# A change to a kernel

A Trainium2 kernel in Tile for eight cores. Each change is traced through the code before it is run; then its result is given, and at the end why.

## The inputs

From the reference program:

~~~python
kernel_name = 'mk_prb_d1_jaxref_r8_880fde'
_drawn_inputs = setup_float32
def setup_float32(seed: int=0):
    np.random.seed(seed)
    _w = jnp.asarray
    def _L0_attn_setup():
        import jax, jax.numpy as jnp
        import numpy as np
        N_HEADS = 16
        D_HEAD = 128
        D_MODEL = 256
        MAXLEN = 256
        key = jax.random.key(0)
        ks = jax.random.split(key, 9)
        b, t = (2, 256)
        hd = N_HEADS * D_HEAD
        init = 0.02
        return {'x': jax.random.normal(ks[0], (b, t, D_MODEL), dtype=jnp.float32), 'Wq': jax.random.normal(ks[1], (D_MODEL, hd), dtype=jnp.float32) * init, 'bq': jnp.zeros((hd,), dtype=jnp.float32), 'Wk': jax.random.normal(ks[2], (D_MODEL, hd), dtype=jnp.float32) * init, 'bk': jnp.zeros((hd,), dtype=jnp.float32), 'Wv': jax.random.normal(ks[3], (D_MODEL, hd), dtype=jnp.float32) * init, 'bv': jnp.zeros((hd,), dtype=jnp.float32), 'Wo': jax.random.normal(ks[4], (hd, D_MODEL), dtype=jnp.float32) * init, 'bo': jnp.zeros((D_MODEL,), dtype=jnp.float32)}
    _L0_attn_in = _L0_attn_setup()
    def _L0_ffn_setup():
        import jax, jax.numpy as jnp
        import numpy as np
        TOPK = 6
        CAP = 128
        ROUTE_SCALE = 1.0
        key = jax.random.key(0)
        k = jax.random.split(key, 6)
        B, T, C = (2, 256, 256)
        E, H, HS = (64, 32, 64)
        std = 0.01
        return {'x': jax.random.normal(k[0], (B, T, C), jnp.float32), 'w_gate': jax.random.normal(k[1], (C, E), jnp.float32) * std, 'w_shared_up': jax.random.normal(k[2], (C, 2 * HS), jnp.float32) * std, 'w_shared_down': jax.random.normal(k[3], (HS, C), jnp.float32) * std, 'w_up': jax.random.normal(k[4], (E, C, 2 * H), jnp.float32) * std, 'w_down': jax.random.normal(k[5], (E, H, C), jnp.float32) * std}
    _L0_ffn_in = _L0_ffn_setup()
    _d = {'L0_attn_x': _L0_attn_in['x'], 'L0_attn_Wq': _L0_attn_in['Wq'], 'L0_attn_bq': _L0_attn_in['bq'], 'L0_attn_Wk': _L0_attn_in['Wk'], 'L0_attn_bk': _L0_attn_in['bk'], 'L0_attn_Wv': _L0_attn_in['Wv'], 'L0_attn_bv': _L0_attn_in['bv'], 'L0_attn_Wo': _L0_attn_in['Wo'], 'L0_attn_bo': _L0_attn_in['bo'], 'L0_ffn_w_gate': _L0_ffn_in['w_gate'], 'L0_ffn_w_shared_up': _L0_ffn_in['w_shared_up'], 'L0_ffn_w_shared_down': _L0_ffn_in['w_shared_down'], 'L0_ffn_w_up': _L0_ffn_in['w_up'], 'L0_ffn_w_down': _L0_ffn_in['w_down']}
    _x0 = _d['L0_attn_x']
    _d['L0_attn_x'] = jax.random.normal(jax.random.fold_in(jax.random.key(0), 1), (4, 1024, 256), dtype=_x0.dtype)
    del _x0
    return _d
def setup_float32(seed=0):
    import zlib
    import numpy as np
    out = dict(_drawn_inputs(seed))
    spreads = {'L0_attn_bq': (0.0, 0.8),
     'L0_attn_bk': (0.0, 0.8),
     'L0_attn_bv': (0.0, 0.1),
     'L0_attn_bo': (0.0, 0.1)}
    factors = {'L0_attn_Wq': 8.0,
     'L0_attn_Wk': 8.0,
     'L0_ffn_w_gate': 8.0,
     'L0_ffn_w_shared_up': 8.0,
     'L0_ffn_w_shared_down': 8.0,
     'L0_ffn_w_up': 8.0,
     'L0_ffn_w_down': 8.0}
    for name, (base, spread) in spreads.items():
        noise = np.random.default_rng([zlib.crc32(name.encode()), seed]).standard_normal(out[name].shape)
        drawn = base * np.exp(spread * noise) if base else spread * noise
        out[name] = jnp.asarray(drawn.astype(out[name].dtype))
    for name, factor in factors.items():
        out[name] = (out[name] * factor).astype(out[name].dtype)
    return out
def setup_inputs():
    return {k: jnp.asarray(v).astype(jnp.bfloat16) for k, v in setup_float32(0).items()}
~~~

## The kernel

This version passes the check below.

~~~python
import numpy as np
import concourse.bass as bass
from concourse import mybir
F32 = mybir.dt.float32
BF = mybir.dt.bfloat16
I32 = mybir.dt.int32
AF = mybir.ActivationFunctionType
ALU = mybir.AluOpType
AX = mybir.AxisListType
def input_shard_spec():
    e8 = ("core_a", "core_b", "hbm")
    return {
        "L0_attn_x": (("core_a", "core_b"), None, None),
        "L0_attn_Wk": (None, "hbm"),
        "L0_attn_bk": ("hbm",),
        "L0_attn_Wv": (None, "hbm"),
        "L0_attn_bv": ("hbm",),
        "L0_attn_Wo": ("hbm", None),
        "L0_ffn_w_up": (e8, None, None),
        "L0_ffn_w_down": (e8, None, None),
    }
def kernel(tc, ins, outs):
    nc = tc.nc
    with tc.sbuf_pool(name="c", bufs=1) as cp, tc.sbuf_pool(name="w", bufs=2) as wp, \
            tc.psum_pool(name="pb", bufs=2) as pb, tc.psum_pool(name="po", bufs=2) as po, \
            tc.psum_pool(name="p1", bufs=1) as p1:
        wrecv = cp.tile([128, 8, 32], BF, name="wrecv")
        precv = cp.tile([128, 8, 32], BF, name="precv")
        evs = [cp.tile([128, 8, 512], BF, name=f"ev{c}") for c in range(4)]
        bsr = cp.tile([128, 8, 1024], BF, name="bsr")
        moe_all = nc.dram_tensor("moe_all", [8192, 256], BF)
        xn_all = nc.dram_tensor("xn_all", [4096, 256], BF)
        with tc.collective(replica_groups=[list(range(8))], sems=10,
                           shared_outs=[wrecv[:], precv[:], moe_all[:, :], xn_all[:, :], bsr[:]] + [e[:] for e in evs]) as cc, \
                tc.manual_schedule():
            body(tc, nc, cc, ins, outs, cp, wp, pb, po, p1, wrecv, precv, evs, bsr, moe_all, xn_all)
def body(tc, nc, cc, ins, outs, cp, wp, pb, po, p1, wrecv, precv, evs, bsr, moe_all, xn_all):
    out = outs[0]
    x, Wq, bq, Wk, bk, Wv, bv, Wo, bo, wg, wsu, wsd, wup, wdn = [ins[k] for k in (
        "L0_attn_x", "L0_attn_Wq", "L0_attn_bq", "L0_attn_Wk", "L0_attn_bk", "L0_attn_Wv", "L0_attn_bv",
        "L0_attn_Wo", "L0_attn_bo", "L0_ffn_w_gate", "L0_ffn_w_shared_up", "L0_ffn_w_shared_down",
        "L0_ffn_w_up", "L0_ffn_w_down")]
    V, S, T, G = nc.vector, nc.scalar, nc.tensor, nc.gpsimd
    of = out[:, :, :].rearrange("b t c -> (b t) c")
    xf = x[0]
    SC = 1.0 / float(np.sqrt(np.float32(128)))
    sems = list(cc.sems)
    xb = cp.tile([128, 8, 256], BF, name="xb")
    nc.sync.dma_start(out=xb[:, 0:4], in_=xf[0:512, :].rearrange("(n p) c -> p n c", p=128))
    nc.scalar.dma_start(out=xb[:, 4:8], in_=xf[512:1024, :].rearrange("(n p) c -> p n c", p=128))
    S.preload_act_table_set("natural_log_exp_and_others")
    pid = nc.partition_id()
    half = pid % 2
    xo = cp.tile([128, 4, 256], BF, name="xo")
    nc.sync.dma_start(out=xo[:], in_=xf[bass.ds(half * 512, 512), :].rearrange("(n p) c -> p n c", p=128))
    wqv = cp.tile([128, 6144], BF, name="wqv")
    Wq_s = wqv[:, 0:4096].rearrange("p (k n) -> p k n", k=2)
    Wv_s = wqv[:, 4096:6144].rearrange("p (k n) -> p k n", k=2)
    nc.scalar.dma_start(out=Wv_s, in_=Wv[:, :].rearrange("(k p) n -> p k n", p=128))
    wg_s = cp.tile([128, 2, 64], BF, name="wg_s")
    nc.sync.dma_start(out=wg_s[:], in_=wg[:, :].rearrange("(k p) n -> p k n", p=128))
    bk_s = cp.tile([128, 8], BF, name="bk_s")
    nc.sync.dma_start(out=bk_s[:], in_=bk[:].rearrange("(j p) -> p j", p=128), allow_slow_non_contiguous=True)
    Wk_s = cp.tile([128, 2, 1024], BF, name="Wk_s")
    nc.sync.dma_start(out=Wk_s[:], in_=Wk[:, :].rearrange("(k p) n -> p k n", p=128))
    bq_s = cp.tile([128, 16], BF, name="bq_s")
    nc.sync.dma_start(out=bq_s[:], in_=bq[:].rearrange("(j p) -> p j", p=128), allow_slow_non_contiguous=True)
    for i in range(2):
        nc.sync.dma_start(out=Wq_s[:, :, 1024 * i:1024 * i + 1024], in_=Wq[:, 1024 * i:1024 * i + 1024].rearrange("(k p) n -> p k n", p=128))
    wsu_s = cp.tile([128, 2, 128], BF, name="wsu_s")
    nc.sync.dma_start(out=wsu_s[:], in_=wsu[:, :].rearrange("(k p) n -> p k n", p=128))
    wsd_s = cp.tile([64, 256], BF, name="wsd_s")
    nc.sync.dma_start(out=wsd_s[:], in_=wsd[:, :])
    wup_s = cp.tile([128, 2, 8, 64], BF, name="wup_s")
    for k in range(2):
        nc.sync.dma_start(out=wup_s[:, k], in_=wup[:, k * 128:(k + 1) * 128, :].rearrange("e p h -> p e h"))
    wdz = cp.tile([128, 4, 2, 256], BF, name="wdz")
    bv_s = cp.tile([128, 8], BF, name="bv_s")
    nc.sync.dma_start(out=bv_s[:], in_=bv[:].rearrange("(j p) -> p j", p=128), allow_slow_non_contiguous=True)
    bo_s = cp.tile([1, 256], BF, name="bo_s")
    nc.sync.dma_start(out=bo_s[:], in_=bo[:].rearrange("(o p) -> o p", o=1))
    Wo_s = cp.tile([128, 8, 256], BF, name="Wo_s")
    nc.sync.dma_start(out=Wo_s[:], in_=Wo[:, :].rearrange("(h p) n -> p h n", p=128))
    ones_b = cp.tile([128, 256], BF, name="ones_b")
    V.memset(ones_b[:], 1.0)
    eps = cp.tile([128, 1], F32, name="eps")
    V.memset(eps[:], 1e-5)
    onef = cp.tile([128, 1], F32, name="onef")
    V.memset(onef[:], 1.0)
    one1 = cp.tile([1, 128], BF, name="one1")
    V.memset(one1[:], 1.0)
    bt = cp.tile([128, 4, 32], BF, name="bt")
    V.memset(bt[:], 0.0)
    seg = cp.tile([128, 8, 32], BF, name="seg")
    V.memset(seg[:], 1.0)
    V.memset(seg[:, :, 0:1], 0.0)
    blk = cp.tile([128, 2, 4], BF, name="blk")
    V.memset(blk[:], 0.0)
    for e in range(4):
        V.memset(blk[32 * e:32 * e + 32, 0, e:e + 1], 1.0)
    ident = cp.tile([128, 128], BF, name="ident")
    G.affine_select(ident[:], ones_b[:, 0:128], pattern=[[-1, 128]], compare_op=ALU.is_equal, fill=0.0, base=0, channel_multiplier=1)
    ustr = cp.tile([128, 128], BF, name="ustr")
    G.affine_select(ustr[:], ones_b[:, 0:128], pattern=[[1, 128]], compare_op=ALU.is_gt, fill=0.0, base=0, channel_multiplier=-1)
    tri2 = cp.tile([128, 2, 128], BF, name="tri2")
    G.affine_select(tri2[:], ones_b[:].rearrange("p (a t) -> p a t", a=2), pattern=[[0, 2], [1, 128]], compare_op=ALU.is_ge, fill=0.0, base=0, channel_multiplier=-1)
    uinc = tri2[:, 0]
    iof = cp.tile([128, 128], BF, name="iof")
    G.iota(iof[:], pattern=[[1, 128]], base=0, channel_multiplier=0, allow_small_or_imprecise_dtypes=True)
    iop = cp.tile([128, 1], F32, name="iop")
    G.iota(iop[:], pattern=[[0, 1]], base=0, channel_multiplier=1, allow_small_or_imprecise_dtypes=True)
    i4 = cp.tile([128, 32, 4], F32, name="i4")
    G.iota(i4[:], pattern=[[4, 32], [1, 4]], base=0, channel_multiplier=0, allow_small_or_imprecise_dtypes=True)
    rowid = cp.tile([128, 8, 2, 4], F32, name="rowid")
    G.iota(rowid[:], pattern=[[1024, 8], [512, 2], [1, 4]], base=1, channel_multiplier=0, allow_small_or_imprecise_dtypes=True)
    vv = cp.tile([128, 8, 8, 130], BF, name="vv")
    G.memset(vv[:, :, :, 128:130], 1.0)
    G.memset(wdz[:], 0.0)
    basep = cp.tile([128, 8, 256], BF, name="basep")
    G.memset(basep[:], 0.0)
    wdn_v = wdn[:, :, :].rearrange("(g e) h d -> e h g d", e=4)
    for e in range(4):
        nc.sync.dma_start(out=wdz[32 * e:32 * e + 32, e], in_=wdn_v[e])
    warm = p1.tile([128, 512], F32, name="warm", tag="y")
    for i in range(14):
        T.matmul(warm[:, 0:256], lhsT=ones_b[:, 0:128], rhs=ones_b[:], start=True, stop=True)
    mvb = cp.tile([128, 8, 2], F32, name="mvb")
    rsb = cp.tile([128, 8], F32, name="rsb")
    nmr = cp.tile([128, 8], F32, name="nmr")
    xnT = cp.tile([128, 2, 1024], BF, name="xnT")
    xoT = cp.tile([128, 2, 512], BF, name="xoT")
    st = cp.tile([128, 8, 6], F32, name="st")
    def rstd(dst, var):
        S.activation(dst, var, AF.Ln, bias=eps[:, 0:1])
        S.activation(dst, dst, AF.Exp, scale=-0.5)
    def norm_v(i):
        V.tensor_scalar(xb[:, i], xb[:, i], mvb[:, i, 0:1], rsb[:, i:i + 1], op0=ALU.subtract, op1=ALU.mult)
    def norm_s(i):
        S.activation(xb[:, i], xb[:, i], AF.Identity, scale=rsb[:, i:i + 1], bias=nmr[:, i:i + 1])
    def transp4(src, i0):
        pt = pb.tile([128, 2, 4, 128], BF, name="pt", tag="big")
        for a in range(4):
            for k in range(2):
                T.transpose(pt[:, k, a], src[:, i0 + a, k * 128:(k + 1) * 128], ident[:])
        return pt
    def half_ln(g):
        sl = slice(4 * g, 4 * g + 4)
        rstd(rsb[:, sl], mvb[:, sl, 1])
    def half_norm(g):
        sl = slice(4 * g, 4 * g + 4)
        V.scalar_tensor_tensor(nmr[:, sl], mvb[:, sl, 0], -1.0, rsb[:, sl], op0=ALU.mult, op1=ALU.mult)
        norm_v(4 * g)
        norm_v(4 * g + 1)
        norm_s(4 * g + 2)
        norm_s(4 * g + 3)
        pt = transp4(xb, 4 * g)
        V.tensor_copy(xnT[:, 1, 512 * g:512 * g + 512], pt[:, 1].rearrange("p a t -> p (a t)"))
        S.activation(xnT[:, 0, 512 * g:512 * g + 512], pt[:, 0].rearrange("p a t -> p (a t)"), AF.Copy)
    for i in range(4):
        V.bn_stats(st[:, i], xb[:, i])
    for i in range(4):
        V.bn_aggr(mvb[:, i], st[:, i])
    half_ln(0)
    for i in range(4, 6):
        V.bn_stats(st[:, i], xb[:, i])
    half_norm(0)
    for i in range(6, 8):
        V.bn_stats(st[:, i], xb[:, i])
    for i in range(4, 8):
        V.bn_aggr(mvb[:, i], st[:, i])
    half_ln(1)
    kT = cp.tile([128, 8, 1024], BF, name="kT")
    qT = cp.tile([128, 8, 64, 16], BF, name="qT")
    bkf = cp.tile([128, 8], F32, name="bkf")
    bqf = cp.tile([128, 16], F32, name="bqf")
    xnoT = cp.tile([128, 2, 512], BF, name="xnoT")
    def projV(i, eng):
        q = pb.tile([128, 8, 128], F32, name="q", tag="big")
        for k in range(2):
            for c in range(2):
                T.matmul(q[:, 4 * c:4 * c + 4].rearrange("p h d -> p (h d)"), lhsT=xnT[:, k, i * 128:(i + 1) * 128], rhs=Wv_s[:, k, c * 512:(c + 1) * 512], start=k == 0, stop=k == 1)
        if eng is S:
            S.activation(vv[:, i, :, 0:128], q[:], AF.Copy)
        else:
            V.tensor_copy(vv[:, i, :, 0:128], q[:])
    def projK(h, eng):
        q = pb.tile([128, 1024], F32, name="q", tag="big")
        for k in range(2):
            for c in range(2):
                T.matmul(q[:, c * 512:(c + 1) * 512], lhsT=Wk_s[:, k, h * 128:(h + 1) * 128], rhs=xnT[:, k, c * 512:(c + 1) * 512], start=k == 0, stop=k == 1)
        if eng is S:
            S.activation(kT[:, h], q[:], AF.Identity, bias=bkf[:, h:h + 1])
        else:
            V.tensor_scalar(kT[:, h], q[:], bkf[:, h:h + 1], None, op0=ALU.add)
    def projQ(j, eng):
        q = pb.tile([128, 2, 512], F32, name="q", tag="big")
        for a in range(2):
            for k in range(2):
                T.matmul(q[:, a], lhsT=Wq_s[:, k, (j + a) * 128:(j + a + 1) * 128], rhs=xnoT[:, k], start=k == 0, stop=k == 1)
        if eng is S:
            for a in range(2):
                S.activation(qT[:, :, :, j + a], q[:, a].rearrange("p (h r) -> p h r", h=8), AF.Identity, bias=bqf[:, j + a:j + a + 1])
        else:
            V.tensor_tensor(qT[:, :, :, j:j + 2].rearrange("p h r j -> p j (h r)"), q[:], bqf[:, j:j + 2].unsqueeze(2).broadcast_to([128, 2, 512]), op=ALU.add)
    projV(0, S)
    pt = transp4(xo, 0)
    S.activation(xoT[:], pt[:].rearrange("p k a t -> p k (a t)"), AF.Copy)
    half_norm(1)
    projV(1, S)
    csum_s = cp.tile([128, 64], F32, name="csum_s")
    sc = cp.tile([128, 4, 64], F32, name="sc")
    lgt = po.tile([128, 5, 64], F32, name="lgt", tag="o")
    for k in range(2):
        T.matmul(lgt[:, 4], lhsT=ones_b[:, 0:128], rhs=wg_s[:, k], start=k == 0, stop=k == 1)
    for i in range(4):
        for k in range(2):
            T.matmul(lgt[:, i], lhsT=xoT[:, k, i * 128:(i + 1) * 128], rhs=wg_s[:, k], start=k == 0, stop=k == 1)
    mvo = cp.tile([128, 4, 2], F32, name="mvo")
    V.tensor_copy(mvo[:], mvb[:, bass.ds(half * 4, 4), :])
    rso = cp.tile([128, 4], F32, name="rso")
    V.tensor_copy(rso[:], rsb[:, bass.ds(half * 4, 4)])
    V.tensor_copy(csum_s[:], lgt[:, 4])
    V.tensor_copy(bkf[:], bk_s[:])
    for i in range(4):
        V.scalar_tensor_tensor(sc[:, i], csum_s[:], mvo[:, i, 0:1], lgt[:, i], op0=ALU.mult, op1=ALU.subtract)
    for i in range(4):
        S.activation(sc[:, i], sc[:, i], AF.Exp, scale=rso[:, i:i + 1])
    S.activation(sc[:], sc[:], AF.Ln, bias=onef[:, 0:1])
    S.activation(sc[:], sc[:], AF.Exp, scale=-1.0)
    xno = cp.tile([128, 4, 256], BF, name="xno")
    V.tensor_copy(xno[:], xb[:, bass.ds(half * 4, 4), :])
    projV(2, S)
    inc = cc.remote_dma_broadcast_einops(xn_all[:, :].rearrange("(r p i) c -> r p (i c)", r=8, p=128), xno[:].rearrange("p i c -> p (i c)"), remote_sem=sems[9], repeat="R P F -> S R P F")
    cc.wait_inc(sems[9], inc, acquire=[xn_all[:, :]])
    m8 = cp.tile([128, 4, 8], F32, name="m8")
    sr = cp.tile([128, 4, 64], F32, name="sr")
    wsum = cp.tile([128, 4], F32, name="wsum")
    for i in range(4):
        V.max(m8[:, i], sc[:, i])
    V.reduce_sum(wsum[:], m8[:, :, 0:6], axis=AX.X)
    V.memset(m8[:, :, 6:8], -3.0)
    V.reciprocal(wsum[:], wsum[:])
    projV(3, S)
    for i in range(4):
        V.match_replace(sr[:, i], m8[:, i], sc[:, i], -1e-30)
    V.tensor_tensor(sr[:], sc[:], sr[:], op=ALU.subtract)
    wsend = cp.tile([128, 8, 32], BF, name="wsend")
    V.tensor_tensor(wsend[:].rearrange("p r (k e) -> p k r e", k=4), sr[:].rearrange("p k (r e) -> p k r e", r=8),
                    wsum[:].unsqueeze(2).unsqueeze(3).broadcast_to([128, 4, 8, 8]), op=ALU.mult)
    inc = cc.remote_dma_broadcast_einops(wrecv[:], wsend[:], remote_sem=sems[0], rearrange="R P S F -> S P R F")
    cc.wait_inc(sems[0], inc, acquire=[wrecv[:]])
    projK(0, S)
    projK(1, S)
    for e in range(4):
        V.tensor_copy(bt[32 * e:32 * e + 32, e, :], ustr[32 * e:32 * e + 32, 32 * e:32 * e + 32])
    idv = ident[:].rearrange("p (b f) -> p b f", f=4)
    m3 = cp.tile([128, 1], F32, name="m3")
    V.reduce_sum(m3[:], idv[:, :, 3], axis=AX.X)
    V.tensor_scalar(blk[:, 1], blk[:, 0], m3[:, 0:1], 508.0, op0=ALU.mult, op1=ALU.mult)
    nust = cp.tile([128, 2, 128], BF, name="nust")
    V.tensor_scalar(nust[:, 0], ustr[:], -1.0, None, op0=ALU.add)
    V.tensor_scalar(nust[:, 1], ident[:], -256.0, None, op0=ALU.mult)
    V.tensor_copy(xnoT[:], xnT[:, :, bass.ds(half * 512, 512)])
    V.tensor_copy(bqf[:], bq_s[:])
    R = cp.tile([128, 2, 256], BF, name="R")
    projK(2, V)
    projK(3, S)
    projK(4, S)
    M0 = cp.tile([128, 8, 32], BF, name="M0")
    M0f = M0[:].rearrange("p e t -> p (e t)")
    wr_v = wrecv[:].rearrange("p r (k e) -> p e (r k)", k=4)
    V.tensor_scalar(M0[:], wr_v, 0.0, None, op0=ALU.is_gt)
    W0 = cp.tile([128, 8, 32], BF, name="W0")
    S.activation(W0[:], wr_v, AF.Copy)
    acps = po.tile([128, 2, 256], F32, name="acps", tag="o")
    for g in range(2):
        T.matmul(acps[:, g, 0:128], lhsT=M0[:, 4 * g:4 * g + 4, :].rearrange("p e t -> p (e t)"), rhs=uinc, start=True, stop=True)
    wps = p1.tile([128, 2, 128], BF, name="wps", tag="t")
    for g in range(2):
        T.transpose(wps[:, g], W0[:, 4 * g:4 * g + 4, :].rearrange("p e t -> p (e t)"), ident[:])
    tl = cp.tile([128, 2], BF, name="tl")
    V.tensor_copy(tl[:], acps[:, :, 127])
    projK(5, S)
    cps = p1.tile([128, 2], F32, name="cps", tag="y")
    T.matmul(cps[:], lhsT=bt[:].rearrange("p e t -> p (e t)"), rhs=tl[:], start=True, stop=True)
    V.tensor_scalar(R[:, :, 128:256], wps[:], 0.0, None, op0=ALU.max)
    ce = cp.tile([128, 3, 2], F32, name="ce")
    V.tensor_copy(ce[:, 0], cps[:])
    V.tensor_tensor(ce[:, 1], cps[:], tl[:], op=ALU.add)
    V.tensor_scalar(ce[:, 2], cps[:], 128.0, None, op0=ALU.min)
    GE = cp.tile([128, 2, 2, 128], BF, name="GE")
    OH = cp.tile([128, 2, 128], BF, name="OH")
    for g in range(2):
        for a in range(2):
            V.tensor_scalar(GE[:, a, g], iof[:], ce[:, a, g:g + 1], None, op0=ALU.is_ge)
    V.tensor_tensor(OH[:], GE[:, 0], GE[:, 1], op=ALU.subtract)
    for g in range(2):
        V.tensor_scalar(R[:, g, 0:128], acps[:, g, 0:128], ce[:, 2, g:g + 1], None, op0=ALU.add)
    projK(6, S)
    pstar = cp.tile([128, 8], F32, name="pstar")
    wslot = cp.tile([128, 8], F32, name="wslot")
    tfl = cp.tile([128, 8], F32, name="tfl")
    tok = cp.tile([128, 8], I32, name="tok")
    gsb = cp.tile([128, 8, 128], BF, name="gsb")
    tt = p1.tile([128, 2, 4], F32, name="tt", tag="y")
    for g in range(2):
        for a in range(2):
            T.matmul(tt[:, g], lhsT=GE[:, 1, g], rhs=blk[:, a], start=a == 0, stop=a == 1)
    jk = cp.tile([128, 128], F32, name="jk")
    xg = cp.tile([128, 8, 256], BF, name="xg")
    for q in range(2):
        for e in range(4 * q, 4 * q + 4):
            g, b0 = e // 4, 32 * (e % 4)
            gs = po.tile([128, 256], F32, name="gs", tag="o")
            T.matmul(gs[:], lhsT=OH[b0:b0 + 32, g, :], rhs=R[b0:b0 + 32, g, :], start=True, stop=True, tile_position=(b0, 0))
            V.tensor_scalar(jk[:], gs[:, 0:128], iop[:, 0:1], None, op0=ALU.is_le, op1=ALU.add, accum_out=pstar[:, e:e + 1])
            S.activation(gsb[:, e], gs[:, 128:256], AF.Copy)
            if e == 1:
                projK(7, S)
            if e == 5:
                projV(5, S)
        sl = slice(4 * q, 4 * q + 4)
        V.scalar_tensor_tensor(tfl[:, sl], pstar[:, sl], 4.0, tt[:, q], op0=ALU.mult, op1=ALU.add)
        V.tensor_scalar(tok[:, sl], tfl[:, sl], 4095.0, None, op0=ALU.min)
        projV(4 + 2 * q, S)
        for e in range(4 * q, 4 * q + 4):
            G.indirect_dma_start(out=xg[:, e], out_offset=None, in_=xn_all[:, :], in_offset=bass.IndirectOffsetOnAxis(ap=tok[:, e:e + 1], axis=0))
    ppos = po.tile([128, 2, 256], F32, name="ppos", tag="o")
    T.matmul(ppos[:, 1], lhsT=ones_b[:, 0:128], rhs=M0f, start=True, stop=True)
    T.matmul(ppos[:, 0], lhsT=nust[:, 0], rhs=M0f, start=True, stop=False)
    T.matmul(ppos[:, 0], lhsT=nust[:, 1], rhs=M0f, start=False, stop=True)
    cum = cp.tile([128, 256], F32, name="cum")
    V.tensor_tensor_scan(cum[:], seg[:].rearrange("p e t -> p (e t)"), ppos[:, 1], 0.0, op0=ALU.mult, op1=ALU.add)
    projV(7, S)
    V.tensor_tensor(cum[:], cum[:], ppos[:, 0], op=ALU.add)
    psend = cp.tile([128, 8, 32], BF, name="psend")
    V.tensor_scalar(psend[:].rearrange("p r (k e) -> p e (r k)", k=4), cum[:].rearrange("p (e t) -> p e t", e=8), 256.0, 128.0, op0=ALU.add, op1=ALU.min)
    inc = cc.remote_dma_broadcast_einops(precv[:], psend[:], remote_sem=sems[1], rearrange="R P S F -> S P R F")
    cc.wait_inc(sems[1], inc, acquire=[precv[:]])
    projQ(0, S)
    for e in range(8):
        V.scalar_tensor_tensor(jk[:], iof[:], pstar[:, e:e + 1], gsb[:, e, 0:128], op0=ALU.is_equal, op1=ALU.mult, accum_out=wslot[:, e:e + 1])
    projQ(2, S)
    gT = po.tile([128, 512], F32, name="gT", tag="o")
    yT = po.tile([128, 512], F32, name="yT", tag="o")
    for k in range(2):
        T.matmul(gT[0:64, :], lhsT=wsu_s[:, k, 64:128], rhs=xnoT[:, k], start=k == 0, stop=k == 1)
    for k in range(2):
        T.matmul(yT[0:64, :], lhsT=wsu_s[:, k, 0:64], rhs=xnoT[:, k], start=k == 0, stop=k == 1)
    es = cp.tile([64, 512], F32, name="es")
    S.activation(es[:], gT[0:64, :], AF.Exp, scale=-1.0)
    S.activation(es[:], es[:], AF.Ln, bias=onef[0:64, 0:1])
    S.activation(es[:], es[:], AF.Exp, scale=-1.0)
    projQ(4, V)
    V.tensor_tensor(es[:], es[:], gT[0:64, :], op=ALU.mult)
    hsT = cp.tile([64, 512], BF, name="hsT")
    V.tensor_tensor(hsT[:], es[:], yT[0:64, :], op=ALU.mult)
    projQ(6, S)
    projQ(8, V)
    cvp = p1.tile([128, 512], F32, name="cvp", tag="y")
    for h in range(8):
        T.matmul(cvp[0:1, 0:256], lhsT=bv_s[:, h:h + 1], rhs=Wo_s[:, h], start=h == 0, stop=h == 7)
    cv_s = cp.tile([1, 256], BF, name="cv_s")
    V.tensor_copy(cv_s[:], cvp[0:1, 0:256])
    cvb = cp.tile([128, 256], F32, name="cvb")
    base = cp.tile([128, 4, 256], F32, name="base")
    for q in range(2):
        acc = po.tile([128, 2, 256], F32, name="acc", tag="o")
        for a in range(2):
            i = 2 * q + a
            T.matmul(acc[:, a], lhsT=hsT[:, i * 128:(i + 1) * 128], rhs=wsd_s[:], start=True, stop=False)
            T.matmul(acc[:, a], lhsT=one1[:], rhs=bo_s[:], start=False, stop=True)
        V.tensor_tensor(base[:, 2 * q:2 * q + 2], acc[:], xo[:, 2 * q:2 * q + 2], op=ALU.add)
    projQ(10, S)
    cvq = p1.tile([128, 512], F32, name="cvq", tag="y")
    T.matmul(cvq[:, 0:256], lhsT=one1[:], rhs=cv_s[:], start=True, stop=True)
    V.tensor_copy(cvb[:], cvq[:, 0:256])
    projQ(12, V)
    projQ(14, S)
    xgT = xnT[:].rearrange("p k (e t) -> p k e t", e=8)
    sg = cp.tile([128, 8, 32], F32, name="sg")
    hb = cp.tile([128, 8, 32], BF, name="hb")
    hT = cp.tile([128, 2, 128], BF, name="hT")
    outr = xg
    def ffn_T(g):
        xt = p1.tile([128, 2, 4, 128], BF, name="xt", tag="y")
        for e in range(4):
            for k in range(2):
                T.transpose(xt[:, k, e], xg[:, 4 * g + e, k * 128:(k + 1) * 128], ident[:])
        V.tensor_copy(xgT[:, :, 4 * g:4 * g + 4], xt[:])
    def ffn_up():
        up = p1.tile([128, 8, 64], F32, name="up", tag="y")
        for e in range(8):
            for k in range(2):
                T.matmul(up[:, e], lhsT=xgT[:, k, e], rhs=wup_s[:, k, e], start=k == 0, stop=k == 1)
        S.activation(sg[:], up[:, :, 0:32], AF.Exp, scale=-1.0)
        S.activation(sg[:], sg[:], AF.Ln, bias=onef[:, 0:1])
        S.activation(sg[:], sg[:], AF.Exp, scale=-1.0)
        V.tensor_tensor(sg[:], sg[:], up[:, :, 0:32], op=ALU.mult)
        V.tensor_tensor(sg[:], sg[:], up[:, :, 32:64], op=ALU.mult)
        V.tensor_tensor(hb[:], sg[:], wslot[:].unsqueeze(2).broadcast_to([128, 8, 32]), op=ALU.mult)
    def ffn_hT():
        ht = p1.tile([128, 2, 128], BF, name="ht", tag="y")
        for k in range(2):
            T.transpose(ht[:, k], hb[:, 4 * k:4 * k + 4].rearrange("p e h -> p (e h)"), ident[:])
        V.tensor_copy(hT[:], ht[:])
    def ffn_down(q):
        g = q // 2
        dn = p1.tile([128, 2, 256], F32, name="dn", tag="y")
        for a in range(2):
            T.matmul(dn[:, a], lhsT=hT[:, g], rhs=wdz[:, 2 * (q % 2) + a, g], start=True, stop=True)
        V.tensor_copy(outr[:, 2 * q:2 * q + 2], dn[:])
    def ffn_send(g):
        inc = cc.remote_dma_broadcast_einops(moe_all[:, :].rearrange("(r g p e) c -> g r p (e c)", r=8, g=2, p=128)[g], outr[:, 4 * g:4 * g + 4].rearrange("p e c -> p (e c)"),
                                             remote_sem=sems[2 + g], repeat="R P F -> S R P F")
        cc.wait_inc(sems[2 + g], inc, acquire=[moe_all[:, :]])
    gath = wqv[:].rearrange("p (k j c) -> p k j c", k=4, j=6)
    rid = cp.tile([128, 4, 8, 8], F32, name="rid")
    vld = cp.tile([128, 4, 8, 8], BF, name="vld")
    r8 = cp.tile([128, 4, 8], F32, name="r8")
    ri8 = cp.tile([128, 4, 8], I32, name="ri8")
    def own_rows():
        G.memset(wqv[:], 0.0)
        pr_v = precv[:].rearrange("p r (k e) -> p k r e", k=4)
        V.tensor_scalar(vld[:], pr_v, 128.0, None, op0=ALU.is_lt)
        for k in range(4):
            V.scalar_tensor_tensor(rid[:, k], pr_v[:, k], 4.0, rowid[:].rearrange("p r g e -> p r (g e)"), op0=ALU.mult, op1=ALU.add)
        V.tensor_tensor(rid[:], rid[:], vld[:], op=ALU.mult)
        for k in range(4):
            V.max(r8[:, k], rid[:, k].rearrange("p r e -> p (r e)"))
        V.tensor_scalar(ri8[:], r8[:], -1.0, None, op0=ALU.add)
    def own_gather(k):
        for j in range(6):
            G.indirect_dma_start(out=gath[:, k, j], out_offset=None, in_=moe_all[:, :], in_offset=bass.IndirectOffsetOnAxis(ap=ri8[:, k, j:j + 1], axis=0),
                                 bounds_check=8191, oob_is_err=False)
    s3 = cp.tile([128, 3, 256], BF, name="s3")
    bsend = cp.tile([128, 4, 256], BF, name="bsend")
    def own_sum(k):
        V.tensor_tensor(s3[:], gath[:, k, 0:3], gath[:, k, 3:6], op=ALU.add)
        V.tensor_tensor(s3[:, 0], s3[:, 0], s3[:, 1], op=ALU.add)
        V.tensor_tensor(s3[:, 0], s3[:, 0], s3[:, 2], op=ALU.add)
        V.tensor_tensor(bsend[:, k], base[:, k], s3[:, 0], op=ALU.add)
    def own_send():
        inc = cc.remote_dma_broadcast_einops(bsr[:], bsend[:].rearrange("p k c -> p (k c)"), remote_sem=sems[4], repeat="R P F -> S P R F")
        cc.wait_inc(sems[4], inc, acquire=[bsr[:]])
        V.tensor_copy(basep[:, bass.ds(half * 4, 4), :], bsend[:])
    qf = qT[:].rearrange("p h r j -> p h (r j)")
    units = [(c, h) for c in (3, 2, 1, 0) for h in range(8)]
    strips_of = {}
    for c in range(4):
        order = [2 * c + 1] + list(range(2 * c, -1, -1))
        strips = [[]]
        col = 0
        for i in order:
            wdt = 128 if i == 2 * c + 1 else 256
            if col + wdt > 1024:
                strips.append([])
                col = 0
            strips[-1].append((i, col, 256 - wdt, wdt))
            col += wdt
        strips_of[c] = strips
    where = {}
    osbs = {}
    oTs = {}
    ys = {}
    ysbs = {}
    def emit_S(u, si):
        c, h = units[u]
        t0 = 256 * c
        strip = strips_of[c][si]
        n = strip[-1][1] + strip[-1][3]
        s_ps = pb.tile([128, 1024], F32, name="s_ps", tag="big")
        for (i, cl, off, wdt) in strip:
            lo = cl
            while lo < cl + wdt:
                hi = min(cl + wdt, (lo // 512 + 1) * 512)
                T.matmul(s_ps[:, lo:hi], lhsT=kT[:, h, i * 128:(i + 1) * 128], rhs=qf[:, h, t0 + off + lo - cl:t0 + off + hi - cl], start=True, stop=True)
                lo = hi
        pT = wp.tile([128, 1024], BF, name="pT", bufs=6)
        S.activation(pT[:, 0:n], s_ps[:, 0:n], AF.Exp, scale=SC)
        if si == 0:
            V.tensor_tensor(pT[:, 0:256], pT[:, 0:256], tri2[:].rearrange("p a t -> p (a t)"), op=ALU.mult)
        for (i, cl, off, wdt) in strip:
            where[u, i] = (pT, cl, off)
    def emit_AV(u):
        c, h = units[u]
        o_ps = po.tile([128, 2, 129], F32, name="o_ps", tag="o")
        for a in range(2):
            last = 2 * c + a
            seq = list(range(last, -1, -1))
            for n, i in enumerate(seq):
                pT, cl, off = where[u, i]
                a0 = cl + 128 * a - off
                T.matmul(o_ps[:, a], lhsT=pT[:, a0:a0 + 128], rhs=vv[:, i, h, 0:129], start=n == 0, stop=n == last)
        rl = wp.tile([128, 2], F32, name="rl")
        V.reciprocal(rl[:], o_ps[:, :, 128])
        osb = wp.tile([128, 2, 128], BF, name="osb", bufs=3)
        V.tensor_tensor(osb[:], o_ps[:, :, 0:128], rl[:].unsqueeze(2).broadcast_to([128, 2, 128]), op=ALU.mult)
        osbs[u] = osb
    def emit_T(u):
        ot = p1.tile([128, 2, 128], BF, name="ot", tag="t")
        for a in range(2):
            T.transpose(ot[:, a], osbs[u][:, a], ident[:])
        oT = wp.tile([128, 2, 128], BF, name="oT", bufs=7)
        S.activation(oT[:], ot[:], AF.Copy)
        oTs[u] = oT
    def send_ev(c):
        ev = evs[c]
        inc = cc.remote_dma_broadcast_einops(ev[:], ysbs[c][:].rearrange("p a c -> p (a c)"), remote_sem=sems[5 + c], repeat="R P F -> S P R F")
        cc.wait_inc(sems[5 + c], inc, acquire=[ev[:]])
    def emit_O(u):
        c, h = units[u]
        if h == 0:
            ys[c] = p1.tile([128, 2, 256], F32, name="y", tag="y")
        y = ys[c]
        for a in range(2):
            T.matmul(y[:, a], lhsT=oTs[u][:, a], rhs=Wo_s[:, h], start=(h == 0 and a == 0), stop=(h == 7 and a == 1), skip_group_check=True)
        if h == 7:
            ysb = wp.tile([128, 2, 256], BF, name="ysb")
            ysbs[c] = ysb
            if c == 0:
                V.tensor_tensor(ysb[:], y[:], basep[:, 0:2], op=ALU.add)
                send_ev(0)
            else:
                V.tensor_tensor(ysb[:], y[:], cvb[:].unsqueeze(1).broadcast_to([128, 2, 256]), op=ALU.add)
                if c > 1:
                    send_ev(c)
    def c1_send():
        V.tensor_tensor(ysbs[1][:], ysbs[1][:], basep[:, 2:4], op=ALU.add)
        send_ev(1)
        V.tensor_tensor(basep[:, 0:2], basep[:, 0:2], cvb[:].unsqueeze(1).broadcast_to([128, 2, 256]), op=ALU.add)
    fins = {}
    def pair_sum(c, b0=0, b1=4):
        fin = evs[c][:].rearrange("p (b d) (a c) -> p b d a c", d=2, a=2)[:, :, 0]
        fins[c] = fin
        for b in range(b0, b1):
            V.tensor_tensor(fin[:, b].rearrange("p a c -> p (a c)"), evs[c][:, 2 * b], evs[c][:, 2 * b + 1], op=ALU.add)
    def add_base(c):
        k0 = 2 * (c % 2)
        for b in range(4):
            V.tensor_tensor(fins[c][:, b].rearrange("p a c -> p (a c)"), fins[c][:, b].rearrange("p a c -> p (a c)"), bsr[:, 2 * b + 1, k0 * 256:k0 * 256 + 512], op=ALU.add)
    def store(c):
        t0 = 256 * c
        for b in range(4):
            nc.sync.dma_start(out=of[b * 1024 + t0:b * 1024 + t0 + 256, :].rearrange("(n p) c -> p n c", p=128), in_=fins[c][:, b])
    L = lambda f, *a: (lambda: f(*a))
    hooks = {
        (-2, "B"): [L(ffn_T, 0)],
        (-1, "B"): [L(ffn_T, 1)],
        (0, "B"): [ffn_up],
        (1, "B"): [ffn_hT, own_rows],
        (1, "C"): [L(ffn_down, 0)],
        (2, "B"): [L(ffn_down, 1), L(ffn_send, 0)],
        (2, "C"): [L(ffn_down, 2)],
        (3, "B"): [L(ffn_down, 3), L(ffn_send, 1)],
        (9, "A"): [L(own_gather, 0), L(own_gather, 1)],
        (14, "C"): [L(own_sum, 0), L(own_gather, 2), L(own_gather, 3)],
        (16, "C"): [L(pair_sum, 3)],
        (18, "C"): [L(own_sum, 1)],
        (23, "C"): [L(own_sum, 2)],
        (26, "C"): [L(pair_sum, 2)],
        (28, "C"): [L(own_sum, 3), own_send, c1_send],
    }
    N = len(units)
    ostart = 4
    nextO = 0
    for u in range(-2, N + 4):
        for f in hooks.get((u, "A"), []):
            f()
        if 0 <= u + 2 < N:
            for si in range(len(strips_of[units[u + 2][0]])):
                emit_S(u + 2, si)
        if 0 <= u - 2 < N:
            emit_T(u - 2)
        for f in hooks.get((u, "B"), []):
            f()
        if 0 <= u < N:
            emit_AV(u)
        for _ in range(2):
            if u >= ostart and nextO <= min(u - 3, N - 1):
                emit_O(nextO)
                nextO += 1
        for f in hooks.get((u, "C"), []):
            f()
    add_base(3)
    store(3)
    add_base(2)
    store(2)
    pair_sum(1)
    store(1)
    pair_sum(0)
    store(0)
~~~

## The check

Each version is built for the chip and then run in the instruction-level simulator with its race detector on. The run must end, and the outputs must be finite and agree with the reference within bounds. A version can fail by a data race, a semaphore race, a deadlock, NaN or inf, wrong values, a read of memory that it has not written, or a refusal by the build. The simulator fills memory that was never written with NaN and refuses most reads of bytes that still belong to an earlier tile. Tile gives a tile its slot at its first write; tiles of one tag take their slots in the order in which the code first writes them, while other ready work may be reordered; a deadlock over slots is found when the kernel is built. The race detector takes semaphore waits and drains, with what follows from them, as order. Queue order serves between TensorE's matmuls and transposes, except in the row-tile case below; on another engine it does not order a compute instruction's write after an earlier compute instruction's read, whatever the distance. It also counts as data races, when nothing orders them, two engines on one PSUM bank and 32-partition quadrant, reads included; two matmuls from different row tiles of one tiling mode into one bank and quadrant; and two Pool instructions in which different Q7 cores both read or both write the same 16 partitions, the cores being counted from each operand's start partition. A wait on an engine's compute instruction covers its earlier compute instructions. Most reads of SBUF or PSUM bytes last written under another tensor's name are refused, padding included.

## Change 1, to the kernel above

~~~diff
--- before.py
+++ after.py
@@ -1,6 +1,7 @@
 import numpy as np
 import concourse.bass as bass
 from concourse import mybir
+from concourse.replica_groups import get_cc_xor_peer_info
 F32 = mybir.dt.float32
 BF = mybir.dt.bfloat16
 I32 = mybir.dt.int32
@@ -34,6 +35,15 @@
                            shared_outs=[wrecv[:], precv[:], moe_all[:, :], xn_all[:, :], bsr[:]] + [e[:] for e in evs]) as cc, \
                 tc.manual_schedule():
             body(tc, nc, cc, ins, outs, cp, wp, pb, po, p1, wrecv, precv, evs, bsr, moe_all, xn_all)
+def to_rank0(tc, cc, dst, src, sem):
+    for arm in tc.SwitchCoreId([mybir.EngineType.Pool], n=128):
+        r = arm.logical % 8
+        peer = get_cc_xor_peer_info(arm.logical, r, node_id_4=arm.node_id_4)
+        cc.remote_dma(dst[:, r], src, remote_sem=sem, pid=peer.peer_pid, routing_id=peer.peer_routing_id,
+                      dma_engine_mask=peer.peer_dma_mask)
+        if r == 0:
+            n = sum(get_cc_xor_peer_info(arm.logical + q, q, node_id_4=arm.node_id_4).peer_dma_mask.bit_count() for q in range(8))
+            cc.wait_inc(sem, n, acquire=[dst[:]])
 def body(tc, nc, cc, ins, outs, cp, wp, pb, po, p1, wrecv, precv, evs, bsr, moe_all, xn_all):
     out = outs[0]
     x, Wq, bq, Wk, bk, Wv, bv, Wo, bo, wg, wsu, wsd, wup, wdn = [ins[k] for k in (
@@ -441,8 +451,7 @@
         V.tensor_tensor(s3[:, 0], s3[:, 0], s3[:, 2], op=ALU.add)
         V.tensor_tensor(bsend[:, k], base[:, k], s3[:, 0], op=ALU.add)
     def own_send():
-        inc = cc.remote_dma_broadcast_einops(bsr[:], bsend[:].rearrange("p k c -> p (k c)"), remote_sem=sems[4], repeat="R P F -> S P R F")
-        cc.wait_inc(sems[4], inc, acquire=[bsr[:]])
+        to_rank0(tc, cc, bsr, bsend[:].rearrange("p k c -> p (k c)"), sems[4])
         V.tensor_copy(basep[:, bass.ds(half * 4, 4), :], bsend[:])
     qf = qT[:].rearrange("p h r j -> p h (r j)")
     units = [(c, h) for c in (3, 2, 1, 0) for h in range(8)]
@@ -506,8 +515,7 @@
         oTs[u] = oT
     def send_ev(c):
         ev = evs[c]
-        inc = cc.remote_dma_broadcast_einops(ev[:], ysbs[c][:].rearrange("p a c -> p (a c)"), remote_sem=sems[5 + c], repeat="R P F -> S P R F")
-        cc.wait_inc(sems[5 + c], inc, acquire=[ev[:]])
+        to_rank0(tc, cc, ev, ysbs[c][:].rearrange("p a c -> p (a c)"), sems[5 + c])
     def emit_O(u):
         c, h = units[u]
         if h == 0:
~~~

### Trace

1. The diff, in its order.
- Hunk 1 imports `get_cc_xor_peer_info`.
- Hunk 2 adds `to_rank0`: a Pool switch over 128 core ids, one `cc.remote_dma` into `dst[:, r]` on a peer, and a `cc.wait_inc` under `if r == 0`.
- Hunk 3 changes `own_send`: the broadcast of `bsend` into `bsr` on `sems[4]`, with its wait, becomes `to_rank0`.
- Hunk 4 changes `send_ev`: the broadcast of `ysbs[c]` into `evs[c]` on `sems[5 + c]`, with its wait, becomes `to_rank0`.
- No tile, PSUM bank or pool tag is added.

2. Shapes.
- `ev` is [128, 8, 512] BF, so `dst[:, r]` is [128, 512]. The source `ysbs[c][:].rearrange("p a c -> p (a c)")` is [128, 2*256] = [128, 512].
- `bsr` is [128, 8, 1024], so its slice is [128, 1024]. `bsend` is [128, 4*256] = [128, 1024].
- Both ends are SBUF and BF, so there is no cast and no PSUM operand. The shapes agree.

3. Destination. With `r = arm.logical % 8`, the peer is the xor partner by `r`.
- Logical 0: r = 0, peer 0 (itself), slot 0.
- Logical 3: r = 3, peer 3 xor 3 = 0, slot 3.
- Logical 7: r = 7, peer 0, slot 7.
- Logical 11: r = 3, peer 8, the first core of the next group.

Eight senders fill eight different slots on rank 0, so no two remote writes touch the same bytes. On rank 0 the slot order equals the old `R` order, which `pair_sum` reads as `2 * b` and `2 * b + 1`.

4. Semaphore count on rank 0. The line `n = sum(get_cc_xor_peer_info(arm.logical + q, q, ...).peer_dma_mask.bit_count() for q in range(8))` asks for the same pair (logical q, xor q) that sender q uses, and sums the engine masks. The Trainium skill's DMA page says that each participating engine's last descriptor raises the semaphore after that engine's data; a full sum over the masks therefore means that all eight transfers have landed, if `remote_dma` raises by one per mask bit. The builder's exact increment is not printed. Each of `sems[4]` to `sems[8]` serves one transfer round, so no other round's increments can satisfy the wait. On the printed lines nothing contradicts the count.

5. Source reuse. `ysb` has tag slots `bufs=2`, and c = 3 and c = 1 share a slot. The write of `ysbs[1]` must follow the DMA read of `ysbs[3]`. That read is recorded on a tile inside the switch, and the release of the tile depends on all its accessors. `V.tensor_copy(basep[...], bsend[:])` only reads `bsend` beside a DMA read of it, which is harmless. `c1_send` changes `ysbs[1]` before its own send. These accesses are closed.

6. Cross-core overwrite on rank 0. Could `pair_sum` write `fin` into `evs[c]` while a sender still writes there? On rank 0 `cc.wait_inc(sem, n, acquire=[dst[:]])` counts all eight senders before the tile is acquired, and `evs[c]` is used for one c only. No later remote write reaches it.

7. Who writes `evs[c]` on ranks 1 to 7? Before the change, the broadcast with `"R P F -> S P R F"` wrote every slot on every S, and each core waited for it. After the change, all eight `remote_dma` calls aim at rank 0, by step 3. A search for other writers of `evs` gives only the `fin` outputs of `pair_sum` and `add_base`, written in place after their reads. `bsr` has no other writer at all. Thus on ranks 1 to 7 neither `evs[c]` nor `bsr` receives a byte from any source.

8. Does any line keep ranks 1 to 7 from reading them? The hook `(16, "C"): [L(pair_sum, 3)]` is plain Python outside any switch, so every core executes it. Its first trip, b = 0, reads `evs[3][:, 0]` and `evs[3][:, 1]`; b = 1 reads slots 2 and 3; b = 3 reads 6 and 7. On rank 3, for example, the arm has r = 3, sends `ysb` to rank 0 and skips the wait, so VectorE proceeds to read slots 0 and 1 of a tile that nothing has filled on that core. `evs` are tiles of the bufs=1 pool `cp` under names of their own, so no earlier data stands there: the bytes are never-written ones, which the simulator holds as NaN.

9. Further reads on the same cores. `add_base(3)` and `add_base(2)` read `bsr[:, 2 * b + 1, ...]`, equally unwritten there. `store(c)` then writes `fins[c]` to the whole of `out` from every core; it carries no rank guard. `input_shard_spec` shards inputs only, and the printed lines declare no output owner.

10. Can the missing wait on ranks 1 to 7 hang anything? Their own `sems[4]` to `sems[8]` are neither raised nor awaited. Rank 0 needs only the senders, which wait for nothing from rank 0 at that point. No cycle shows. The 128 arms hold a handful of Pool instructions each, and space in SBUF does not grow.

11. Weighing. Rank 0 looks sound: its slots, count and wait agree. The certain fault on every schedule is on ranks 1 to 7, where `pair_sum(3)` reads `evs[3]` with no writer; it is met before `add_base` reads `bsr`. The check names a read of unwritten memory as a failure. The version escapes only if rank 0 alone is examined, which the printed lines do not say. The forecast is a read of never-written memory.

Verdict before the run: it reads memory that it has not written, or goes out of bounds (chance of passing: 33 in 100).

### Result

The version read memory that it had not written, or went out of bounds.

~~~text
concourse.bass_interp.WorkerFailure: Worker process crashed during simulation: 2 (exit code 1), 3 (exit code 1), 5 (exit code 1), 6 (exit code 1), 7 (exit code 1), 8 (exit code 1)
Worker 2 raised RuntimeError: Attempt to read data for sbuf tensor ev3_114 (id: 11) accessed memory that's uninitialized
(The other workers' errors are in this exception's `raised`, and on stderr.)
~~~

## Why change 1 failed

Another version passed the same check. Against the failing version:

~~~diff
--- before.py
+++ after.py
@@ -537,20 +537,25 @@
         V.tensor_tensor(ysbs[1][:], ysbs[1][:], basep[:, 2:4], op=ALU.add)
         send_ev(1)
         V.tensor_tensor(basep[:, 0:2], basep[:, 0:2], cvb[:].unsqueeze(1).broadcast_to([128, 2, 256]), op=ALU.add)
-    fins = {}
-    def pair_sum(c, b0=0, b1=4):
-        fin = evs[c][:].rearrange("p (b d) (a c) -> p b d a c", d=2, a=2)[:, :, 0]
-        fins[c] = fin
-        for b in range(b0, b1):
-            V.tensor_tensor(fin[:, b].rearrange("p a c -> p (a c)"), evs[c][:, 2 * b], evs[c][:, 2 * b + 1], op=ALU.add)
+    def fin(c, b):
+        return evs[c][:, 2 * b]
+    def pair_sum(c):
+        for b in range(4):
+            V.tensor_tensor(fin(c, b), fin(c, b), evs[c][:, 2 * b + 1], op=ALU.add)
     def add_base(c):
         k0 = 2 * (c % 2)
         for b in range(4):
-            V.tensor_tensor(fins[c][:, b].rearrange("p a c -> p (a c)"), fins[c][:, b].rearrange("p a c -> p (a c)"), bsr[:, 2 * b + 1, k0 * 256:k0 * 256 + 512], op=ALU.add)
+            V.tensor_tensor(fin(c, b), fin(c, b), bsr[:, 2 * b + 1, k0 * 256:k0 * 256 + 512], op=ALU.add)
     def store(c):
         t0 = 256 * c
         for b in range(4):
-            nc.sync.dma_start(out=of[b * 1024 + t0:b * 1024 + t0 + 256, :].rearrange("(n p) c -> p n c", p=128), in_=fins[c][:, b])
+            nc.sync.dma_start(out=of[b * 1024 + t0:b * 1024 + t0 + 256, :].rearrange("(n p) c -> p n c", p=128), in_=fin(c, b).rearrange("p (n c) -> p n c", n=2))
+    def rank0_only(engines, *fs):
+        for arm in tc.SwitchCoreId(engines, n=128):
+            if arm.logical % 8 == 0:
+                for f in fs:
+                    f()
+    ET = mybir.EngineType
     L = lambda f, *a: (lambda: f(*a))
     hooks = {
         (-2, "B"): [L(ffn_T, 0)],
@@ -563,10 +568,10 @@
         (3, "B"): [L(ffn_down, 3), L(ffn_send, 1)],
         (9, "A"): [L(own_gather, 0), L(own_gather, 1)],
         (14, "C"): [L(own_sum, 0), L(own_gather, 2), L(own_gather, 3)],
-        (16, "C"): [L(pair_sum, 3)],
+        (16, "C"): [L(rank0_only, [ET.DVE], L(pair_sum, 3))],
         (18, "C"): [L(own_sum, 1)],
         (23, "C"): [L(own_sum, 2)],
-        (26, "C"): [L(pair_sum, 2)],
+        (26, "C"): [L(rank0_only, [ET.DVE], L(pair_sum, 2))],
         (28, "C"): [L(own_sum, 3), own_send, c1_send],
     }
     N = len(units)
@@ -590,11 +595,4 @@
                 nextO += 1
         for f in hooks.get((u, "C"), []):
             f()
-    add_base(3)
-    store(3)
-    add_base(2)
-    store(2)
-    pair_sum(1)
-    store(1)
-    pair_sum(0)
-    store(0)
+    rank0_only([ET.DVE, ET.SP], L(add_base, 3), L(store, 3), L(add_base, 2), L(store, 2), L(pair_sum, 1), L(store, 1), L(pair_sum, 0), L(store, 0))
~~~

The change turns two broadcasts into sends with one receiver. In `to_rank0` core r takes `get_cc_xor_peer_info(arm.logical, r, ...)`, and r xor r is 0, so all eight `cc.remote_dma(dst[:, r], ...)` land on rank 0 of the group. On ranks 1 to 7 no transfer fills `evs` or `bsr` any more; `pair_sum` writes `evs` there only from what it has read in it.

The reader stayed common: `(16, "C"): [L(pair_sum, 3)]` runs on every core and adds `evs[3][:, 2 * b]` to `evs[3][:, 2 * b + 1]`. Only the rank 0 arm announces a count. A reader after the join would wait for that total, but the join pads the other arms up to it, so ranks 1 to 7 pass without data and read `ev3` unwritten. That is the message from worker 2. The rule, no read of unwritten bytes, comes from the check and the message.

Formerly the pushes in `send_ev` and `own_send` filled every slot on every core.

The repair puts `pair_sum`, `add_base` and `store` under `if arm.logical % 8 == 0`. This cures it: the unwritten reads are gone, and so are the stores made from them.

On a chip those seven cores would store meaningless sums to `out`. Whether `out` is shared, or theirs is read, is not printed; not run.

The trace in hindsight. The forecast was right, by the right cause; steps 7 and 8 decided it. Step 10 is false in "neither raised nor awaited": the join pads the counts of ranks 1 to 7 up to rank 0's total, and `pair_sum`, coming after the join, waits for it. Step 8 shares this in "skips the wait, so VectorE proceeds": that read meets the padded count. No hang follows either way.

Step 4 left the increment per mask bit unprinted; the passing version keeps `to_rank0` and so supports the count in the simulator. Step 9's second fault, `bsr` read on all cores, is real and was not reached; the passing version lacks it. Step 9's doubt about who owns the output is settled for this check: stores from rank 0 suffice.

To carry over. When a broadcast becomes a send to one core, list every later reader of the destination and check that it runs on the receiving core alone; a wait announced in one arm and padded at the join brings no data to the others.
